# A change to a kernel

A Trainium2 kernel in raw Bass. Each change is traced through the code before it is run; then its result is given, and at the end why.

## The inputs

From the reference program:

~~~python
kernel_name = 'mk_hybrid_d1_jaxref_r8_9f1d19'
~~~

The reference program's inputs, by name, type and shape:

~~~text
L0_attn_a_x: float32 [4, 512, 256]
L0_attn_a_Wq: float32 [256, 256]
L0_attn_a_bq: float32 [256]
L0_attn_a_Wk: float32 [256, 256]
L0_attn_a_bk: float32 [256]
L0_attn_a_Wv: float32 [256, 256]
L0_attn_a_bv: float32 [256]
L0_attn_a_Wo: float32 [256, 256]
L0_attn_a_bo: float32 [256]
L0_attn_b_Wv: float32 [256, 256]
L0_attn_b_Wg: float32 [256, 256]
L0_attn_b_bg: float32 [256]
L0_attn_b_Wq: float32 [256, 256]
L0_attn_b_bq: float32 [256]
L0_attn_b_Wo: float32 [256, 256]
L0_ffn_W1: float32 [1024, 256]
L0_ffn_W2: float32 [256, 1024]
L0_ffn_W3: float32 [1024, 256]
~~~

## The kernel

This version passes the check below. Parts that the changes do not touch are left out, as marked.

~~~python
from contextlib import ExitStack
import concourse.bass as bass
from concourse import mybir
F32 = mybir.dt.float32
F32R = mybir.dt.float32r
ALU = mybir.AluOpType
ACT = mybir.ActivationFunctionType
AX = mybir.AxisListType
P = 128
BATCH, SEQ, D = 4, 512, 256
HEADS, HD = 16, 16
HID = 1024
TT = SEQ // P
KD = D // P
GROUPS = 4
GH = HEADS // GROUPS
FT = HID // P
SLOTS = GROUPS * TT * GH
AHEAD = 25
TURN = 15
OUT_PE, OUT_ADD = (5, 10), (9, 14)
LN_PE = (18, 20)
STAT_AT, NORM_AT = (40, 41, 42, 43), (53, 54, 55, 56)
LN_LATER = 42
QK_PE, QK_OUT, RING_IN = (21, 25, 29, 33), (25, 29, 33, 37), (26, 30, 34, 49)
V_PE, V_PLACE = (38, 42), (48, 49, 57)
QUIET = (SLOTS - AHEAD + 3) // 4 * 4
SPLIT_AT = (41, 42, 43, 44, 45, 46, 47, 54, 57, 59, 61, 63)
OUT_SLOT = 2
LAG = 2
QROWS = 4 * HD
MROW = 96
DMA = 16
EPS = 1e-5
DECAY = 0.95
MSCALE = float((1.0 - DECAY) ** 0.5)
QI, KI = 0, 1
def build(nc, x, wq, wk, wv, wo, bqk_d, bv, bo, mv_, mg, mq, bgq_d, mo, w1, w2, w3, ident_d, had_d, out):
    ctx = ExitStack()
    with ctx:
        def sb(name, shape, dt=F32):
            return ctx.enter_context(nc.sbuf_tensor(name, shape, dt))
        def sem(name):
            return ctx.enter_context(nc.semaphore(name))
        X = sb("X", [P, BATCH * TT, D])
        XNs = sb("XNs", [P, TT, D])
        xf = sb("xf", [P, KD, SEQ])
        xTh = sb("xTh", [P, 2, KD, SEQ], F32R)
        xTl = sb("xTl", [P, 2, KD, SEQ], F32R)
        ring = sb("ring", [P, GROUPS, 2, GH, SEQ], F32R)
        PR = sb("PR", [P, 8, SEQ])
        Vp = sb("Vp", [P, TT, HEADS, 2 * HD])
        vst = sb("vst", [P, TT, D])
        qf = sb("qf", [P, 2, SEQ])
        qh = sb("qh", [P, 2, SEQ], F32R)
        ql = sb("ql", [P, 2, SEQ], F32R)
        OT = sb("OT", [P, SEQ // 32, 32])
# ... lines 58 to 63 left out
        WOh = sb("WOh", [P, GROUPS, D], F32R)
        WOl = sb("WOl", [P, GROUPS, D], F32R)
        bqk = sb("bqk", [P, 4])
# ... lines 67 to 79 left out
        eps = sb("eps", [P, BATCH * TT])
        mhalf = sb("mhalf", [P, BATCH * TT])
        decay = sb("decay", [P, 1])
        spare = sb("spare", [P, 1])
        credit = sb("credit", [P, 1])
        PS = ctx.enter_context(nc.psum_tensor("PS", [P, 8, SEQ], F32))
        OB, MB = PS[:, 6, :], PS[:, 7, :]
        qscr = nc.dram_tensor("qk_scratch", [BATCH, 2, 2, 2, HD, HEADS // 2, SEQ], F32, kind="Internal").ap()
        mscr = nc.dram_tensor("max_scratch", [GROUPS, 2 * GH * TT, P // 32, 32], F32, kind="Internal").ap()
        wscr = nc.dram_tensor("weight_scratch", [4, P, KD * HID], F32, kind="Internal").ap()
        W_UP, W_LIN, W_DOWN, W_MEM = range(4)
        def parts(slot):
            v = ring[:, slot, :, :, :].rearrange("p a h n -> p a (h n)")
            return v[:, 0, :], v[:, 1, :]
        def quarter(slot, i):
            return tuple(v[:, i * SEQ:(i + 1) * SEQ] for v in parts(slot))
        x_in = [sem(f"x_in{b}") for b in range(BATCH)]
        wqk_in, wv_in, wo_in, bias_in, ident_in, const_in = (sem(n) for n in ("wqk_in", "wv_in", "wo_in", "bias_in",
                                                                          "ident_in", "const_in"))
        w2_in = sem("w2_in")
        fill_in = [sem(f"fill_in{g}") for g in range(GROUPS)]
        zero_done, one_done, pool_init, whi_done, wlo_done, had_ready, had_copied, fly_done = (
            sem(n) for n in ("zero_done", "one_done", "pool_init", "whi_done", "wlo_done", "had_ready",
                             "had_copied", "fly_done"))
        bst_done, mom_done, veps_done, rstd_done, xns_ready, lnT_ready, x_f, x_hi, x_lo = (
            sem(n) for n in ("bst_done", "mom_done", "veps_done", "rstd_done", "xns_ready", "lnT_ready", "x_f", "x_hi",
                             "x_lo"))
        qk_ready, qk_f, qk_hi, qk_lo, v_ready, v_copied, vp_ready, bo_added = (
            sem(n) for n in ("qk_ready", "qk_f", "qk_hi", "qk_lo", "v_ready", "v_copied", "vp_ready", "bo_added"))
        scr_out = [sem("scr_out0"), sem("scr_out1")]
        ring_in = [sem(f"ring_in{g}") for g in range(GROUPS)]
        s1_ready, max_done, mh_done, ml_done, mt_ready, mscr_out = (
            sem(n) for n in ("s1_ready", "max_done", "mh_done", "ml_done", "mt_ready", "mscr_out"))
        mrow_in = [sem(f"mrow_in{g}") for g in range(GROUPS)]
        st_ready, exp_done, av_done, ot_done, rec_done, otn_done, aof_ready, aoh_done, aol_done, wo_ready, x_done = (
            sem(n) for n in ("st_ready", "exp_done", "av_done", "ot_done", "rec_done", "otn_done", "aof_ready",
                             "aoh_done", "aol_done", "wo_ready", "x_done"))
        scr_w = [sem(f"scr_w{g}") for g in range(4)]
        w_in = [sem(f"w_in{g}") for g in range(4)]
        lhi_done, llo_done, mem_hi, mem_lo = (sem(n) for n in ("lhi_done", "llo_done", "mem_hi", "mem_lo"))
        g_ready, u_ready, sg_done, hf_done, hh_done, hl_done, y_ready = (
            sem(n) for n in ("g_ready", "u_ready", "sg_done", "hf_done", "hh_done", "hl_done", "y_ready"))
        bg_ready, bq_ready, bv_ready, bsg_done, bsq_done, bst2_done, scan_done, load_done, lh_done, ll_done = (
            sem(n) for n in ("bg_ready", "bq_ready", "bv_ready", "bsg_done", "bsq_done", "bst2_done", "scan_done",
                             "load_done", "lh_done", "ll_done"))
        out_done = sem("out_done")
        def windows(eng, slot, tail):
            for k in range(TURN):
                slot(0, k, True, False)
            with eng.Fori(0, BATCH - 1) as b:
                for k in range(TURN, SLOTS):
                    slot(b, k, False, False)
                for k in range(TURN):
                    slot(b + 1, k, False, False)
            for k in range(TURN, SLOTS):
                slot(BATCH - 1, k, False, True)
            tail(BATCH)
        block = ctx.enter_context(nc.Block())
        @block.sync
        def _(sp):
# ... lines 140 to 146 left out
            sp.dma_start(ident[:, :], ident_d).then_inc(ident_in, DMA)
            sp.dma_start(bqk[:, :], bqk_d).then_inc(bias_in, DMA)
            sp.dma_start(PR[:, 0:4, :].rearrange("p a (u n) -> p (a u) n", n=D),
                         w2.rearrange("(f p) n -> p f n", p=P)).then_inc(w2_in, DMA)
            sp.dma_start(had[:, :], had_d).then_inc(w2_in, DMA)
            sp.dma_start(vst[:, :, :], wo.rearrange("g p n -> p g n")).then_inc(wo_in, DMA)
            def constant_rows(g):
                sp.dma_start(ring[QROWS:MROW, g, :, :, :].rearrange("p a h n -> p (a h) n").bitcast(F32),
                             OTn[0:MROW - QROWS, :, :].rearrange("p a c -> p (a c)").unsqueeze(1)
                             .broadcast_to([MROW - QROWS, 2 * GH, SEQ])).then_inc(fill_in[g], DMA)
                sp.dma_start(ring[MROW:MROW + 2, g, KI, :, :].bitcast(F32),
                             AOf[0:2, :].unsqueeze(1).broadcast_to([2, GH, SEQ])).then_inc(fill_in[g], DMA)
# ... lines 159 to 166 left out
            def scratch_out(b, n):
                sp.wait_ge(qk_lo, 4 * b + n + 1)
                mt, qk = n // 2, n % 2
                for part, t in ((0, qh), (1, ql)):
                    sp.dma_start(qscr[b, qk, part, mt, :, :, :].rearrange("r h n -> (r h) n"),
                                 t[:, n % 2, :].bitcast(F32)).then_inc(scr_out[n % 2], DMA)
            def ring_load(b, g, only=None):
                mt, h0 = g // 2, GH * (g % 2)
                for qk in (QI, KI) if only is None else (only,):
                    sp.wait_ge(scr_out[qk], 2 * DMA * (2 * b + mt + 1))
                    for a in range(2):
                        dst = ring[32 * a:32 * a + 32, g, qk, :, :].rearrange("p h n -> p (h n)").bitcast(F32)
                        if qk == QI:
                            src = qscr[b, qk, a, mt, :, h0:h0 + GH, :].rearrange("r h n -> r (h n)")
                            src = src.unsqueeze(0).broadcast_to([2, HD, GH * SEQ])
                        else:
                            src = qscr[b, qk, :, mt, :, h0:h0 + GH, :].rearrange("a r h n -> a r (h n)")
                        sp.dma_start(dst, src).then_inc(ring_in[g], DMA)
            def max_rows(b, g):
                sp.wait_ge(mt_ready, 4 * b + g + 1)
                sp.dma_start(mscr[g, :, :, :].rearrange("k c n -> c k n"), mT[:, :]).then_inc(mscr_out, DMA)
                sp.wait_ge(mscr_out, DMA * (4 * b + g + 1))
                sp.dma_start(ring[MROW:MROW + 2, g, QI, :, :].rearrange("p h n -> p (h n)").bitcast(F32),
                             mscr[g, :, :, :].rearrange("(a k) c n -> a (k c n)", a=2)).then_inc(mrow_in[g], DMA)
            def weights_in(w):
                sp.wait_ge(st_ready, SLOTS * (BATCH - 1) + 16 * (w + 1))
                sp.wait_ge(scr_w[w], (4 if w == W_MEM else 1) * DMA)
                sp.dma_start(parts(w)[1].bitcast(F32), wscr[w, :, :]).then_inc(w_in[w], DMA)
            def layout(w, j, k, src):
                sp.dma_start(wscr[w, :, j * SEQ:(j + k) * SEQ].rearrange("p (k n) -> p k n", k=KD),
                             src.rearrange("(k p) n -> p k n", p=P)).then_inc(scr_w[w], DMA)
# ... lines 198 to 211 left out
            def slot(b, k, first, last):
                g, i = k // 16, k % 16
                if k == 1 and not first:
                    sp.wait_ge(st_ready, SLOTS * b)
                    ring_load(b, 3)
                if i == 9 and not (last and g == 3):
                    max_rows(b + (g + 1) // GROUPS, (g + 1) % GROUPS)
                if first and k == 10:
                    layout(W_UP, 0, 4, w1)
                    layout(W_LIN, 0, 4, w3)
                if first and k == TURN - 1:
                    for j, src in enumerate((mv_, mg, mq, mo)):
                        layout(W_MEM, j, 1, src)
                if not last:
                    if k in QK_OUT:
                        scratch_out(b + 1, QK_OUT.index(k))
                    if k in RING_IN:
                        g1, qk = ((0, QI), (0, KI), (1, None), (2, None))[RING_IN.index(k)]
                        sp.wait_ge(st_ready, SLOTS * b + 16 * (g1 + 1))
                        ring_load(b + 1, g1, qk)
                elif k in (19, 33, 49):
                    weights_in(g - 1)
# ... lines 234 to 240 left out
        def _(pe):
            def mm(dst, lhsT, rhs, start, stop):
                return nc.tensor.matmul(dst, lhsT, rhs, start=start, stop=stop, skip_group_check=True)
            def split_mm(dst, pairs, start=True, stop=True):
                n = 3 * len(pairs)
                ops = [(l, r) for ll, lh, rl, rh in pairs for l, r in ((ll, rh), (lh, rl), (lh, rh))]
                for i, (l, r) in enumerate(ops):
                    last = mm(dst, l, r, start and i == 0, stop and i == n - 1)
                return last
            def ln_transpose(L, dt, bank):
                for t in range(TT):
                    last = nc.tensor.transpose(bank[:, t * P:(t + 1) * P], XNs[:, t, dt * P:(dt + 1) * P], ident[:, :])
                last.then_inc(lnT_ready, 1)
            def xt(par, kt):
                return xTl[:, par, kt, :], xTh[:, par, kt, :]
            def project_qk(b, n, part, bank=MB):
                w, m = n % 2, n // 2 * P
                ops = [(1, 1, 0), (1, 1, 1), (0, 1, 0), (0, 1, 1), (0, 0, 0), (0, 0, 1)]
                if n == 0 and part == 2:
                    pe.wait_ge(x_lo, 2 * (b + 1))
                for i in (2 * part, 2 * part + 1):
                    lo, r, kt = ops[i]
                    lhsT = (WAl if lo else WAh)[:, w, kt, m:m + P]
                    last = mm(bank, lhsT, xt(0, kt)[r], i == 0, i == 5)
                if part == 2:
                    last.then_inc(qk_ready, 1)
            def project_v(b, half, part, bank=MB):
                ops = [(t, kt, l, w) for t in range(2) for kt in range(KD) for l, w in ((0, WAh), (1, WAl), (1, WAh))]
                for i in range(4 * part, 4 * part + 4):
                    t, kt, l, w = ops[i]
                    tok = (2 * half + t) * P
                    last = mm(bank[:, t * D:(t + 1) * D], xt(0, kt)[l][:, tok:tok + P], w[:, 2, kt, :],
                              i % 6 == 0, i % 6 == 5)
                if part == 2:
                    last.then_inc(v_ready, 1)
            def out_projection(b, half, part):
                for t in range(2):
                    ts = slice((2 * half + t) * P, (2 * half + t + 1) * P)
                    last = split_mm(MB[:, t * D:(t + 1) * D],
                                    [(AOl[:, part, ts], AOh[:, part, ts], WOl[:, part, :], WOh[:, part, :])],
                                    part == 0 and t == 0, part == GROUPS - 1)
                if part == 3:
                    last.then_inc(wo_ready, 1)
            def score_qk(b, kk, fresh=False, first=False):
                g, i = kk // 16, kk % 16
                j, t = i // TT, i % TT
                if i == 0:
                    pe.wait_ge(ring_in[g], 4 * DMA * (b + 1))
                    if fresh or first:
                        pe.wait_ge(fill_in[g], 2 * DMA)
                if not (fresh and kk < 3):
                    pe.wait_ge(max_done, SLOTS * b + (kk and kk - 2))
                mm(PS[:, 3 + kk % 3, :], ring[0:MROW, g, QI, j, t * P:(t + 1) * P], ring[0:MROW, g, KI, j, :],
                   True, True).then_inc(s1_ready, 1)
            def score_kq(b, k, first):
                g, i = k // 16, k % 16
                if first and k == 0:
                    pe.wait_ge(v_copied, 2)
                kt, j = i // GH, i % GH
                if i == 0:
                    pe.wait_ge(mrow_in[g], DMA * (b + 1))
                if not (first and k < 3):
                    pe.wait_ge(exp_done, SLOTS * b + (k and k - 2))
                mm(PS[:, k % 3, :], ring[0:MROW + 2, g, KI, j, kt * P:(kt + 1) * P], ring[0:MROW + 2, g, QI, j, :],
                   True, True).then_inc(st_ready, 1)
            def weigh_values(b, g, kt, first=False):
                s = 4 * b + g
                pe.wait_ge(exp_done, 16 * s + 4 * kt + 4)
                if kt == 0:
                    pe.wait_ge(vp_ready, s + 1)
                    if not first:
                        pe.wait_ge(ot_done, s)
                for j in range(GH):
                    last = mm(OB[32 * j:32 * j + 32, :], Vp[:, kt, GH * g + j, :], PR[:, (4 * kt + j) % 8, :],
                              kt == 0, kt == TT - 1)
                last.then_inc(av_done, 1)
            pe.wait_ge(ident_in, DMA)
            pe.wait_ge(xns_ready, 1)
            for dt in range(KD):
                ln_transpose(0, dt, PS[:, dt, :])
            pe.wait_ge(wlo_done, 3)
            pe.wait_ge(x_hi, 2)
            for n in range(4):
                if n == 2:
                    pe.wait_ge(w2_in, 2 * DMA)
                    for j in range(FT // 2):
                        last = mm(PS[:, (0, 1, 6, 7)[j], :], had[:, :], PR[:, j, :], True, True)
                    last.then_inc(had_ready, 1)
                for part in range(3):
                    project_qk(0, n, part, PS[:, 2 + n, :])
            pe.wait_ge(had_copied, 1)
            for half in range(2):
                for part in range(3):
                    project_v(0, half, part, PS[:, half, :])
            pe.wait_ge(qk_f, 4)
            for kk in range(AHEAD):
                score_qk(0, kk, True)
            def slot(b, k, first, last):
                g, i = k // 16, k % 16
                score_kq(b, k, first)
                if first and k == TURN - 1:
                    pe.wait_ge(fill_in[GROUPS - 1], 2 * DMA)
                if i % 4 == (2 if last and k >= QUIET else 1):
                    if i > 3:
                        weigh_values(b, g, i // 4 - 1, first and g == 0)
                    elif g:
                        weigh_values(b, g - 1, TT - 1, first and g == 1)
                    elif not first:
                        weigh_values(b - 1, GROUPS - 1, TT - 1)
                kk = k + AHEAD
                if kk < SLOTS:
                    score_qk(b, kk, False, first)
                elif not last:
                    score_qk(b + 1, kk - SLOTS)
                if not first and (OUT_PE[0] <= k < OUT_PE[0] + 4 or OUT_PE[1] <= k < OUT_PE[1] + 4):
                    if k == OUT_PE[0]:
                        pe.wait_ge(aol_done, 4 * b)
                        pe.wait_ge(v_copied, 2 * b + 2)
                    if k == OUT_PE[0] + 3:
                        pe.wait_ge(aol_done, 4 * b + 1)
                    half = int(k >= OUT_PE[1])
                    if k == OUT_PE[1]:
                        pe.wait_ge(x_done, 2 * b - 1)
                    out_projection(b - 1, half, k - OUT_PE[half])
                if k == LN_PE[0] + LN_LATER * last:
                    pe.wait_ge(xns_ready, b + 2)
                    ln_transpose(b + 1, 0, MB)
                if k == LN_PE[1] + LN_LATER * last:
                    pe.wait_ge(x_f, 2 * b + 3)
                    ln_transpose(b + 1, 1, MB)
                if not last:
                    for n, k0 in enumerate(QK_PE):
                        if k == k0 and n == 0:
                            pe.wait_ge(x_hi, 2 * b + 4)
                        elif k == k0:
                            pe.wait_ge(qk_f, 4 * b + 4 + n)
                        if k0 <= k < k0 + 3:
                            project_qk(b + 1, n, k - k0)
                    for half, k0 in enumerate(V_PE):
                        if k == k0 and half == 0:
                            pe.wait_ge(qk_f, 4 * b + 8)
                        elif k == k0:
                            pe.wait_ge(v_copied, 2 * b + 3)
                        if k0 <= k < k0 + 3:
                            project_v(b + 1, half, k - k0)
            def tail(b):
                weigh_values(b - 1, GROUPS - 1, TT - 1)
                pe.wait_ge(x_f, 2 * b + 2)
                pe.wait_ge(max_done, SLOTS * b)
                for g in range(GROUPS):
# ... lines 391 to 399 left out
            windows(pe, slot, tail)
            def ffn_chunk(p, n, f0, par, last, left=None):
                w1h, w1l = (v.rearrange("p (k n) -> p k n", k=KD) for v in parts(W_UP))
                w3h, w3l = (v.rearrange("p (k n) -> p k n", k=KD) for v in parts(W_LIN))
                w2h, w2l = (v.rearrange("p (f n) -> p f n", f=FT) for v in parts(W_DOWN))
                def down(f):
                    if f == 0:
                        pe.wait_ge(x_done, 2 * (n + BATCH))
                    pe.wait_ge(hl_done, FT * f0 + f + 1)
                    for t in range(TT):
                        ts = slice(t * P, (t + 1) * P)
                        last_ = split_mm(PS[:, 4 + t // 2, t % 2 * D:(t % 2 + 1) * D],
                                         [(AOl[:, f % 4, ts], AOh[:, f % 4, ts], w2l[:, f, :], w2h[:, f, :])],
                                         f == 0 and t % 2 == 0, f == FT - 1)
                        if f == FT - 1 and t % 2:
                            last_.then_inc(y_ready, 1)
                pe.wait_ge(x_lo, 2 * (n + BATCH + 1))
                for f in range(FT):
                    fs = slice(f * P, (f + 1) * P)
# ... lines 419 to 432 left out
            def memory_phase():
                wh, wl = (v.rearrange("p (w k n) -> p w k n", w=4, k=KD) for v in parts(W_MEM))
                tiles = ((1, bg_ready), (0, bv_ready), (2, bq_ready))
                def products(par, m, w, x_lo_part, x_hi_part, ready=None):
                    ms_ = slice(m * P, (m + 1) * P)
                    ops = [(wt[:, w, k, ms_], xTh[:, par, k, :]) for k in range(KD) for wt in (wl, wh)] * x_hi_part
                    ops += [(wh[:, w, k, ms_], xTl[:, par, k, :]) for k in range(KD)] * x_lo_part
                    for i, (l, r) in enumerate(ops):
                        last = mm(PS[:, 3 * m + w, :], l, r, i == 0 and x_hi_part, i == len(ops) - 1 and x_lo_part)
                    if ready:
                        last.then_inc(ready, 1)
                def load_out(c, m):
                    pe.wait_ge(ll_done, KD * c + m + 1)
                    for t in range(TT):
                        ts = slice(t * P, (t + 1) * P)
                        last = split_mm(PS[:, 6 + t // 2, t % 2 * D:(t % 2 + 1) * D],
                                        [(AOl[:, m, ts], AOh[:, m, ts], wl[:, 3, m, :], wh[:, 3, m, :])],
                                        m == 0 and t % 2 == 0, m == KD - 1)
                        if m == KD - 1 and t % 2:
                            last.then_inc(y_ready, 1)
                pe.wait_ge(x_lo, 2 * (2 * BATCH + 1))
                for w, ready in tiles:
                    products(0, 0, w, True, True, ready)
                pe.wait_ge(x_done, 4 * BATCH)
                for c in range(BATCH):
                    n = BATCH + c
                    for w, ready in tiles:
                        if w == 2:
                            pe.wait_ge(xns_ready, n + BATCH + 2)
                            for dt in range(KD):
                                ln_transpose(n + 1, dt, PS[:, 6 + dt, :])
                        products(c % 2, 1, w, True, True, ready)
                    pe.wait_ge(x_f, 2 * (n + BATCH + 2))
                    load_out(c, 0)
                    if c < BATCH - 1:
                        pe.wait_ge(x_hi, 2 * (n + BATCH + 2))
                        for w, _ in tiles:
                            products(1 - c % 2, 0, w, False, True)
                    if c < BATCH - 1:
                        load_out(c, 1)
                        pe.wait_ge(x_lo, 2 * (n + BATCH + 2))
                        for w, ready in tiles:
                            products(1 - c % 2, 0, w, True, False, ready)
                return lambda: load_out(BATCH - 1, 1)
            pe.wait_ge(llo_done, 3 * 4)
            with pe.Fori(0, 2) as i:
                for cc in range(2):
                    ffn_chunk(0, 2 * i + cc, 2 * i + cc, cc, False)
            pe.wait_ge(mem_lo, 4)
            last_load_out = memory_phase()
            for c in range(BATCH):
                ffn_chunk(2, 2 * BATCH + c, BATCH + c, c % 2, c == BATCH - 1, last_load_out if c == 0 else None)
        @block.scalar
        def _(act):
            def hi(dst, src, scale=1.0):
                return nc.scalar.activation(dst, src, ACT.Copy, scale=scale)
            def ln_evacuate(L, dt, bank, fresh=False):
                act.wait_ge(lnT_ready, 2 * L + dt + 1)
                if not fresh:
                    act.wait_ge(x_lo, 2 * L - 1 + dt)
                hi(xf[:, dt, :], bank).then_inc(x_f, 1)
            def ln_hi(L, dt, par):
                act.wait_ge(x_f, 2 * L + dt + 1)
                hi(xTh[:, par, dt, :], xf[:, dt, :]).then_inc(x_hi, 1)
            def qk_evacuate(b, n, bank=MB, fresh=False):
                act.wait_ge(qk_ready, 4 * b + n + 1)
                if not fresh:
                    act.wait_ge(qk_lo, 4 * b + n - 1)
                nc.scalar.activation(qf[:, n % 2, :], bank, ACT.Identity, bias=bqk[:, n:n + 1]).then_inc(qk_f, 1)
            def qk_split(b, n, fresh=False):
                act.wait_ge(qk_f, 4 * b + n + 1)
                if not fresh:
                    act.wait_ge(scr_out[n % 2], 2 * DMA * (2 * b + n // 2))
                hi(qh[:, n % 2, :], qf[:, n % 2, :]).then_inc(qk_hi, 1)
            def v_evacuate(b, half, bank=MB, fresh=False):
                act.wait_ge(v_ready, 2 * b + half + 1)
                if not fresh:
                    act.wait_ge(vp_ready, 4 * b)
                hi(vst[:, 2 * half:2 * half + 2, :].rearrange("p t n -> p (t n)"), bank).then_inc(v_copied, 1)
            act.wait_ge(wqk_in, 2 * DMA)
            for i in range(2):
                hi(WAh[:, i, :, :].rearrange("p k n -> p (k n)"), qf[:, i, :]).then_inc(whi_done, 1)
            act.wait_ge(wv_in, DMA)
            hi(WAh[:, 2, :, :].rearrange("p k n -> p (k n)"), xf[:, 0, :]).then_inc(whi_done, 1)
            act.wait_ge(wlo_done, 3)
            for dt in range(KD):
                ln_evacuate(0, dt, PS[:, dt, :], True)
                ln_hi(0, dt, 0)
            act.wait_ge(bias_in, DMA)
            for n in range(4):
                if n == 2:
                    act.wait_ge(had_ready, 1)
                    for j in range(FT // 2):
                        last = hi(PR[:, j, :], PS[:, (0, 1, 6, 7)[j], :], 1.0 / HID ** 0.5)
                    last.then_inc(had_copied, 1)
                qk_evacuate(0, n, PS[:, 2 + n, :], n < 2)
                qk_split(0, n, n < 2)
            act.wait_ge(wo_in, DMA)
            hi(WOh[:, :, :].rearrange("p g n -> p (g n)"), vst[:, :, :].rearrange("p t n -> p (t n)")).then_inc(whi_done, 1)
            act.wait_ge(wlo_done, 4)
            for half in range(2):
                v_evacuate(0, half, PS[:, half, :], True)
            act.wait_ge(fly_done, 3)
            def slot(b, k, first, last):
                g, i = k // 16, k % 16
                act.wait_ge(st_ready, SLOTS * b + k + 1)
                if k % 4 == 0 and not (first and k < 8):
                    act.wait_ge(av_done, 16 * b + k // 4 - 1)
                if k == 4 and first:
                    act.wait_ge(scr_w[W_DOWN], DMA)
                nc.scalar.activation(PR[:, k % 8, :], PS[:, k % 3, :], ACT.Exp, scale=HD ** -0.5).then_inc(exp_done, 1)
                if i == OUT_SLOT + 4 and not (first and g == 0):
                    act.wait_ge(aof_ready, 4 * b + g)
                    hi(AOh[:, (g - 1) % GROUPS, :], AOf[:, :]).then_inc(aoh_done, 1)
                for dt in range(KD):
                    if k == LN_PE[dt] + LN_LATER * last:
                        ln_evacuate(b + 1, dt, MB)
                    if k == LN_PE[dt] + LN_LATER * last + 1:
                        ln_hi(b + 1, dt, 0)
                if not last:
                    for n, k0 in enumerate(QK_PE):
                        if k == k0 + 2:
                            qk_evacuate(b + 1, n)
                        if k == k0 + 3:
                            qk_split(b + 1, n)
                    if k - 2 in V_PE:
                        v_evacuate(b + 1, V_PE.index(k - 2))
            def tail(b):
                act.wait_ge(aof_ready, 4 * b)
                hi(AOh[:, GROUPS - 1, :], AOf[:, :]).then_inc(aoh_done, 1)
            windows(act, slot, tail)
            def ffn_chunk(n, f0, par, last):
                for f in range(FT):
                    act.wait_ge(g_ready, FT * f0 + f + 1)
                    nc.scalar.activation(PR[:, f % 2, :], PS[:, f % 2, :], ACT.Silu).then_inc(sg_done, 1)
                    act.wait_ge(hf_done, FT * f0 + f + 3)
                    hi(AOh[:, f % 4, :], PR[:, 2 + f % 2, :]).then_inc(hh_done, 1)
                    if f == 5 and not last:
                        for dt in range(KD):
                            ln_evacuate(n + BATCH + 1, dt, PS[:, 6 + dt, :])
                            ln_hi(n + BATCH + 1, dt, 1 - par)
            def mem_chunk(n, par):
                c0 = n - BATCH
                def sigmoid(dst, bank, bias, ready, m, done):
                    act.wait_ge(ready, KD * c0 + m + 1)
                    nc.scalar.activation(dst, bank, ACT.Sigmoid, bias=bias).then_inc(done, 1)
                def gate(m):
                    sigmoid(PR[:, m, :], PS[:, 3 * m + 1, :], bgq[:, m:m + 1], bg_ready, m, bsg_done)
                def query(m):
                    sigmoid(PR[:, 2 + m, :], PS[:, 3 * m + 2, :], bgq[:, 2 + m:3 + m], bq_ready, m, bsq_done)
                def load_hi(m):
                    act.wait_ge(load_done, KD * c0 + m + 1)
                    hi(AOh[:, m, :], PR[:, 4 + m, :]).then_inc(lh_done, 1)
                gate(0)
                query(0)
# ... lines 588 to 604 left out
        def _(dve):
            def pause():
                nc.vector.memset(spare[:, :], 0.0)
            def tile_statistics(x_tile, column):
                return nc.vector.bn_stats(bst[:, column, :], X[:, x_tile, :])
            def moments(n0, count, n):
                dve.wait_ge(bst_done, n)
                pause()
                for t in range(count):
                    last = nc.vector.bn_aggr(mom[:, n0 + t, :], bst[:, n0 + t, :])
                last.then_inc(mom_done, 1)
            def statistics(X0, n0, count, n):
                for t in range(count):
                    last = tile_statistics(X0 + t, n0 + t)
                last.then_inc(bst_done, 1)
                moments(n0, count, n)
            def normalise_tile(x_tile, column, t):
                return nc.vector.tensor_scalar(XNs[:, t, :], X[:, x_tile, :], mom[:, bass.ds(column, 1), 0],
                                               rstd[:, bass.ds(column, 1)], ALU.subtract, ALU.mult)
            def normalise(X0, n0, L, fresh=False):
                if not fresh:
                    dve.wait_ge(lnT_ready, 2 * L)
                for t in range(TT):
                    last = normalise_tile(X0 + t, n0 + t, t)
                last.then_inc(xns_ready, 1)
            def lo(dst, src, h):
                return nc.vector.tensor_tensor(dst, src, h.bitcast(F32), ALU.subtract)
            nc.vector.memset(AOf[:, :], 1.0).then_inc(one_done, 1)
            nc.vector.memset(OTn[:, :, :], 0.0).then_inc(zero_done, 1)
            nc.vector.memset(decay[:, :], DECAY)
            dve.wait_ge(x_in[0], DMA)
            statistics(0, 0, TT, 1)
            for i in range(3):
                if i == 2:
                    dve.wait_ge(rstd_done, 1)
                    normalise(0, 0, 0, True)
                dve.wait_ge(whi_done, i + 1)
                raw = xf[:, 0, :] if i == 2 else qf[:, i, :]
                lo(WAl[:, i, :, :].rearrange("p k n -> p (k n)"), raw, WAh[:, i, :, :].rearrange("p k n -> p (k n)"))\
                    .then_inc(wlo_done, 1)
            for dt in range(KD):
                dve.wait_ge(x_hi, dt + 1)
                lo(xTl[:, 0, dt, :], xf[:, dt, :], xTh[:, 0, dt, :]).then_inc(x_lo, 1)
            for n in range(4):
                if n == 2:
                    for b in range(1, BATCH):
                        dve.wait_ge(x_in[b], DMA)
                    statistics(TT, TT, (BATCH - 1) * TT, 2)
                dve.wait_ge(qk_hi, n + 1)
                lo(ql[:, n % 2, :], qf[:, n % 2, :], qh[:, n % 2, :]).then_inc(qk_lo, 1)
            def row_max(b, kk):
                dve.wait_ge(s1_ready, SLOTS * b + kk + 1)
                nc.vector.tensor_reduce(mxr[:, kk // 16 % 2, kk % 16:kk % 16 + 1], PS[:, 3 + kk % 3, :], AX.X, ALU.max)\
                    .then_inc(max_done, 1)
            def split_max(b, g, fresh=False):
                s, m = 4 * b + g, mxr[:, g % 2, :]
                dve.wait_ge(max_done, 16 * s + 16)
                nc.vector.tensor_scalar(ms[:, 0, :].bitcast(F32R), m, -1.0, None, ALU.mult).then_inc(mh_done, 1)
                dve.wait_ge(mh_done, s + 1)
                nc.vector.scalar_tensor_tensor(ms[:, 1, :], m, -1.0, ms[:, 0, :], ALU.mult, ALU.subtract)\
                    .then_inc(ml_done, 1)
            def transpose_max(s, first=False):
                dve.wait_ge(ml_done, s + 1)
                if not first:
                    dve.wait_ge(mscr_out, DMA * s)
                nc.vector.transpose(mT[:, :], ms[:, :, :].rearrange("p a k -> p (a k)")).then_inc(mt_ready, 1)
            def maxima(b, kk, fresh=False):
                row_max(b, kk)
                if kk % 16 == 15:
                    split_max(b, kk // 16)
                    transpose_max(4 * b + kk // 16, fresh)
            for kk in range(AHEAD):
                maxima(0, kk, True)
                if kk == 15:
                    dve.wait_ge(whi_done, 4)
                    lo(WOl[:, :, :].rearrange("p g n -> p (g n)"), vst[:, :, :].rearrange("p t n -> p (t n)"),
                       WOh[:, :, :].rearrange("p g n -> p (g n)")).then_inc(wlo_done, 1)
            def outputs(s, step):
                if step == 0:
                    dve.wait_ge(av_done, 4 * s)
                    nc.vector.transpose(OT[:, :, :].rearrange("p a c -> p (a c)"), OB).then_inc(ot_done, 1)
                elif step == 1:
                    dve.wait_ge(ot_done, s)
                    nc.vector.reciprocal(rec[:, :], OT[:, :, HD]).then_inc(rec_done, 1)
                elif step == 2:
                    dve.wait_ge(otn_done, s)
                    dve.wait_ge(aol_done, s)
                    nc.vector.transpose(AOf[:, :], OTn[:, :, :].rearrange("p a c -> p (a c)")).then_inc(aof_ready, 1)
            def w_split(w, i):
                if i == 0:
                    dve.wait_ge(w_in[w], DMA)
                h, raw = quarter(w, i)
                nc.vector.tensor_copy(h, raw.bitcast(F32)).then_inc(lhi_done, 1)
                if w != W_UP:
                    dve.wait_ge(lhi_done, 4 * w + i + 1)
                    lo(raw, raw.bitcast(F32), h).then_inc(llo_done, 1)
            def add_attention(b, half, bank=MB):
                dve.wait_ge(wo_ready, 2 * b + half + 1)
                dve.wait_ge(bo_added, b + 1)
                v = X[:, bass.ds(TT * b + 2 * half, 2), :].rearrange("p t n -> p (t n)")
                nc.vector.tensor_tensor(v, v, bank, ALU.add).then_inc(x_done, 1)
            def slot(b, k, first, last):
                g, i = k // 16, k % 16
                kk = k + AHEAD
                if k in OUT_ADD and not first:
                    add_attention(b - 1, OUT_ADD.index(k))
                if first and k == TURN - 1:
                    dve.wait_ge(fill_in[GROUPS - 1], 2 * DMA)
                if OUT_SLOT <= i < OUT_SLOT + 3 and not (first and g == 0):
                    outputs(4 * b + g, i - OUT_SLOT)
                if kk < SLOTS:
                    maxima(b, kk)
                elif not last:
                    maxima(b + 1, kk - SLOTS)
                if k == TURN and not last:
                    normalise(TT * (b + 1), TT * (b + 1), b + 1)
                if last:
                    if k in STAT_AT:
                        t = STAT_AT.index(k)
                        if t == 0:
                            dve.wait_ge(x_done, 2 * b)
                        done = tile_statistics(t, t)
                        if t == TT - 1:
                            done.then_inc(bst_done, 1)
                    if k == STAT_AT[-1] + 1:
                        moments(0, TT, 3)
                    if k in NORM_AT:
                        t = NORM_AT.index(k)
                        if t == 0:
                            dve.wait_ge(rstd_done, 3)
                            dve.wait_ge(lnT_ready, 2 * BATCH)
                        done = normalise_tile(t, t, t)
                        if t == TT - 1:
                            done.then_inc(xns_ready, 1)
                if last and k in SPLIT_AT:
                    w_split(*divmod(SPLIT_AT.index(k), 4))
            def tail(b):
                for step in range(3):
                    outputs(4 * b, step)
                for half in range(2):
                    add_attention(b - 1, half, PS[:, (7, 5)[half], :])
            dve.wait_ge(rstd_done, 2)
            windows(dve, slot, tail)
            def prepare(n, X0):
                statistics(X0, 0, TT, n + 4)
            def ffn_chunk(n, f0, c4, X0, last, split_mem=False, prepared=False):
                for f in range(FT):
                    dve.wait_ge(u_ready, FT * f0 + f + 1)
# ... lines 753 to 755 left out
                    dve.wait_ge(hh_done, FT * f0 + f + 1)
                    lo(AOl[:, f % 4, :], PR[:, 2 + f % 2, :], AOh[:, f % 4, :]).then_inc(hl_done, 1)
                    if f == 1 and not last and not prepared:
                        dve.wait_ge(x_done, 2 * (n + BATCH))
# ... lines 760 to 764 left out
                    if split_mem and f == 5:
                        dve.wait_ge(w_in[W_MEM], DMA)
                        h, raw = (v[:, bass.ds(n * SEQ, SEQ)] for v in parts(W_MEM))
                        nc.vector.tensor_copy(h, raw.bitcast(F32)).then_inc(mem_hi, 1)
                    if split_mem and f == 6:
                        dve.wait_ge(mem_hi, n + 1)
                        lo(raw, raw.bitcast(F32), h).then_inc(mem_lo, 1)
                add_output(n, c4, 4)
            def add_output(n, c4, bank):
                for half in range(2):
                    dve.wait_ge(y_ready, 2 * n + half + 1)
                    v = X[:, bass.ds(c4 + 2 * half, 2), :].rearrange("p t n -> p (t n)")
                    nc.vector.tensor_tensor(v, v, PS[:, bank + half, :], ALU.add).then_inc(x_done, 1)
            def mem_chunk(n, c4, X0, X1):
                c0 = n - BATCH
                for m in range(KD):
# ... lines 781 to 795 left out
                    dve.wait_ge(lh_done, KD * c0 + m + 1)
                    lo(AOl[:, m, :], store, AOh[:, m, :]).then_inc(ll_done, 1)
                    if m:
                        dve.wait_ge(x_done, 2 * (n + BATCH))
# ... lines 800 to 802 left out
            def following(i, cc):
                return TT * (2 * i + 1) if cc == 0 else 2 * TT * (1 - i)
# ... lines 805 to 816 left out
        def _(pool):
            def reciprocal_deviation(n0, count, n):
                pool.wait_ge(mom_done, n)
                nc.gpsimd.tensor_tensor(veps[:, n0:n0 + count], mom[:, n0:n0 + count, 1], eps[:, n0:n0 + count], ALU.add)\
                    .then_inc(veps_done, 1)
                pool.wait_ge(veps_done, n)
                nc.gpsimd.tensor_tensor(rstd[:, n0:n0 + count], veps[:, n0:n0 + count], mhalf[:, n0:n0 + count], ALU.pow)\
                    .then_inc(rstd_done, 1)
            def lo(dst, src, h):
                return nc.gpsimd.tensor_tensor(dst, src, h.bitcast(F32), ALU.subtract)
            def x_lo_part(L, dt, par):
                pool.wait_ge(x_hi, 2 * L + dt + 1)
                lo(xTl[:, par, dt, :], xf[:, dt, :], xTh[:, par, dt, :]).then_inc(x_lo, 1)
            def qk_lo_part(b, n):
                pool.wait_ge(qk_hi, 4 * b + n + 1)
                lo(ql[:, n % 2, :], qf[:, n % 2, :], qh[:, n % 2, :]).then_inc(qk_lo, 1)
            def place_values(b, g, fresh=False):
                pool.wait_ge(v_copied, 2 * b + 2)
                if not fresh:
                    pool.wait_ge(av_done, 16 * b + 4 * g - 12)
                cs = slice(g * GH * HD, (g + 1) * GH * HD)
                nc.gpsimd.tensor_tensor(Vp[:, :, GH * g:GH * (g + 1), 0:HD],
                                        vst[:, :, cs].rearrange("p t (h c) -> p t h c", c=HD),
                                        bvt[:, cs].rearrange("p (h c) -> p h c", c=HD).unsqueeze(1)
                                        .broadcast_to([P, TT, GH, HD]), ALU.add).then_inc(vp_ready, 1)
            def divide(s):
                pool.wait_ge(rec_done, s)
                nc.gpsimd.tensor_tensor(OTn[:, :, 0:HD], OT[:, :, 0:HD],
                                        rec[:, :].unsqueeze(2).broadcast_to([P, SEQ // 32, HD]), ALU.mult)\
                    .then_inc(otn_done, 1)
            def output_lo(s, g):
                pool.wait_ge(aoh_done, s)
                lo(AOl[:, g, :], AOf[:, :], AOh[:, g, :]).then_inc(aol_done, 1)
            def add_bo(b):
                v = X[:, bass.ds(TT * b, TT), :]
                nc.gpsimd.tensor_tensor(v, v, bot[:, :].unsqueeze(1).broadcast_to([P, TT, D]), ALU.add).then_inc(bo_added, 1)
            nc.gpsimd.memset(mhalf[:, :], -0.5)
            nc.gpsimd.memset(eps[:, :], EPS).then_inc(pool_init, 1)
            nc.gpsimd.memset(Vp[:, :, :, HD:HD + 1], 1.0).then_inc(pool_init, 1)
            nc.gpsimd.memset(Vp[:, :, :, HD + 1:], 0.0).then_inc(hf_done, 2)
            pool.wait_ge(pool_init, 2)
            reciprocal_deviation(0, TT, 1)
            pool.wait_ge(had_copied, 1)
            for st in range(3):
                r = 1 << st
                src, dst = (PR[:, 4 * h:4 * h + 4, :].rearrange("p a n -> p (a n)")
                            .rearrange("p (m u r) -> p m u r", u=2, r=r * D) for h in (st % 2, 1 - st % 2))
                if st:
                    pool.wait_ge(fly_done, st)
                nc.gpsimd.tensor_tensor(dst[:, :, 0, :], src[:, :, 0, :], src[:, :, 1, :], ALU.add)
                nc.gpsimd.tensor_tensor(dst[:, :, 1, :], src[:, :, 0, :], src[:, :, 1, :], ALU.subtract).then_inc(fly_done, 1)
            pool.wait_ge(const_in, 3 * DMA)
            for g in range(GROUPS):
                place_values(0, g, True)
            reciprocal_deviation(TT, (BATCH - 1) * TT, 2)
            pool.wait_ge(xns_ready, 1)
            add_bo(0)
            def slot(b, k, first, last):
                g, i = k // 16, k % 16
                if first and k == TURN - 1:
                    pool.wait_ge(fill_in[GROUPS - 1], 2 * DMA)
                if i == OUT_SLOT + 1 and not (first and g == 0):
                    divide(4 * b + g)
                if k == OUT_SLOT + 4 and not first:
                    output_lo(4 * b, GROUPS - 1)
                if k == 9 and not first:
                    place_values(b, GROUPS - 1)
                if k == 50 and not last:
                    pool.wait_ge(xns_ready, b + 2)
                    add_bo(b + 1)
                if k == STAT_AT[-1] + 2 and last:
                    reciprocal_deviation(0, TT, 3)
                for dt in range(KD):
                    if k == LN_PE[dt] + LN_LATER * last + 1:
                        x_lo_part(b + 1, dt, 0)
                if k > 16 and i == OUT_SLOT + 4:
                    output_lo(4 * b + k // 16, k // 16 - 1)
                if not last:
                    if k - 3 in QK_PE:
                        qk_lo_part(b + 1, QK_PE.index(k - 3))
                    if k in V_PLACE:
                        place_values(b + 1, V_PLACE.index(k))
                if last and k in SPLIT_AT[:4]:
                    n = SPLIT_AT.index(k)
                    pool.wait_ge(lhi_done, n + 1)
                    h, raw = quarter(W_UP, n)
                    lo(raw, raw.bitcast(F32), h).then_inc(llo_done, 1)
            nc.gpsimd.memset(credit[:, :], 0.0).then_inc(aol_done, 1)
            def tail(b):
                divide(4 * b)
                output_lo(4 * b, GROUPS - 1)
            windows(pool, slot, tail)
            def prepare(n, par):
                reciprocal_deviation(0, TT, n + 4)
                for dt in range(KD):
                    x_lo_part(n + BATCH + 1, dt, 1 - par)
# ... lines 913 to 918 left out
def kernel(**inputs):
# ... lines 920 to 927 left out
    bqk = np.stack([a["attn_a_bq"][order].reshape(KD, P), a["attn_a_bk"][order].reshape(KD, P)], 1).reshape(2 * KD, P).T
# ... lines 929 to 940 left out
    args = {k: nc.dram_tensor(f"in_{k}", v.shape, mb.dt.from_np(v.dtype), kind="ExternalInput").ap()
            for k, v in arrays.items()}
    args["out"] = nc.dram_tensor("out_0", [BATCH, SEQ, D], F32, kind="ExternalOutput").ap()
# ... lines 944 to 947 left out
~~~

## The check

Each version is built for the chip and then run in the instruction-level simulator with its race detector on. The run must end, and the outputs must be finite and agree with the reference within bounds. A version can fail by a data race, a semaphore race, a deadlock, NaN or inf, wrong values, a read of memory that it has not written, or a refusal by the build. The simulator fills memory that was never written with NaN and refuses most reads of bytes that still belong to an earlier tile.

## Change 1, to the kernel above

~~~diff
--- before.py
+++ after.py
@@ -98,6 +98,7 @@
                                                                           "ident_in", "const_in"))
         w2_in = sem("w2_in")
         fill_in = [sem(f"fill_in{g}") for g in range(GROUPS)]
+        wol_done = sem("wol_done")
         zero_done, one_done, pool_init, whi_done, wlo_done, had_ready, had_copied, fly_done = (
             sem(n) for n in ("zero_done", "one_done", "pool_init", "whi_done", "wlo_done", "had_ready",
                              "had_copied", "fly_done"))
@@ -323,6 +324,7 @@
             for n in range(4):
                 if n == 2:
                     pe.wait_ge(w2_in, 2 * DMA)
+                    pe.wait_ge(x_f, 2)
                     for j in range(FT // 2):
                         last = mm(PS[:, (0, 1, 6, 7)[j], :], had[:, :], PR[:, j, :], True, True)
                     last.then_inc(had_ready, 1)
@@ -333,6 +335,7 @@
                 for part in range(3):
                     project_v(0, half, part, PS[:, half, :])
             pe.wait_ge(qk_f, 4)
+            pe.wait_ge(qk_hi, 4)
             for kk in range(AHEAD):
                 score_qk(0, kk, True)
             def slot(b, k, first, last):
@@ -486,23 +489,20 @@
         def _(act):
             def hi(dst, src, scale=1.0):
                 return nc.scalar.activation(dst, src, ACT.Copy, scale=scale)
-            def ln_evacuate(L, dt, bank, fresh=False):
+            def ln_evacuate(L, dt, bank):
                 act.wait_ge(lnT_ready, 2 * L + dt + 1)
-                if not fresh:
-                    act.wait_ge(x_lo, 2 * L - 1 + dt)
+                act.wait_ge(x_lo, 2 * L - 1 + dt)
                 hi(xf[:, dt, :], bank).then_inc(x_f, 1)
             def ln_hi(L, dt, par):
                 act.wait_ge(x_f, 2 * L + dt + 1)
                 hi(xTh[:, par, dt, :], xf[:, dt, :]).then_inc(x_hi, 1)
-            def qk_evacuate(b, n, bank=MB, fresh=False):
+            def qk_evacuate(b, n):
                 act.wait_ge(qk_ready, 4 * b + n + 1)
-                if not fresh:
-                    act.wait_ge(qk_lo, 4 * b + n - 1)
-                nc.scalar.activation(qf[:, n % 2, :], bank, ACT.Identity, bias=bqk[:, n:n + 1]).then_inc(qk_f, 1)
-            def qk_split(b, n, fresh=False):
+                act.wait_ge(qk_lo, 4 * b + n - 1)
+                nc.scalar.activation(qf[:, n % 2, :], MB, ACT.Identity, bias=bqk[:, n:n + 1]).then_inc(qk_f, 1)
+            def qk_split(b, n):
                 act.wait_ge(qk_f, 4 * b + n + 1)
-                if not fresh:
-                    act.wait_ge(scr_out[n % 2], 2 * DMA * (2 * b + n // 2))
+                act.wait_ge(scr_out[n % 2], 2 * DMA * (2 * b + n // 2))
                 hi(qh[:, n % 2, :], qf[:, n % 2, :]).then_inc(qk_hi, 1)
             def v_evacuate(b, half, bank=MB, fresh=False):
                 act.wait_ge(v_ready, 2 * b + half + 1)
@@ -516,8 +516,8 @@
             hi(WAh[:, 2, :, :].rearrange("p k n -> p (k n)"), xf[:, 0, :]).then_inc(whi_done, 1)
             act.wait_ge(wlo_done, 3)
             for dt in range(KD):
-                ln_evacuate(0, dt, PS[:, dt, :], True)
-                ln_hi(0, dt, 0)
+                act.wait_ge(lnT_ready, dt + 1)
+                hi(xTh[:, 0, dt, :], PS[:, dt, :]).then_inc(x_hi, 1)
             act.wait_ge(bias_in, DMA)
             for n in range(4):
                 if n == 2:
@@ -525,11 +525,13 @@
                     for j in range(FT // 2):
                         last = hi(PR[:, j, :], PS[:, (0, 1, 6, 7)[j], :], 1.0 / HID ** 0.5)
                     last.then_inc(had_copied, 1)
-                qk_evacuate(0, n, PS[:, 2 + n, :], n < 2)
-                qk_split(0, n, n < 2)
+                act.wait_ge(qk_ready, n + 1)
+                if n > 1:
+                    act.wait_ge(scr_out[n % 2], 2 * DMA)
+                nc.scalar.activation(qh[:, n % 2, :], PS[:, 2 + n, :], ACT.Identity, bias=bqk[:, n:n + 1]).then_inc(qk_hi, 1)
             act.wait_ge(wo_in, DMA)
             hi(WOh[:, :, :].rearrange("p g n -> p (g n)"), vst[:, :, :].rearrange("p t n -> p (t n)")).then_inc(whi_done, 1)
-            act.wait_ge(wlo_done, 4)
+            act.wait_ge(wol_done, 1)
             for half in range(2):
                 v_evacuate(0, half, PS[:, half, :], True)
             act.wait_ge(fly_done, 3)
@@ -642,7 +644,12 @@
                 raw = xf[:, 0, :] if i == 2 else qf[:, i, :]
                 lo(WAl[:, i, :, :].rearrange("p k n -> p (k n)"), raw, WAh[:, i, :, :].rearrange("p k n -> p (k n)"))\
                     .then_inc(wlo_done, 1)
+            dve.wait_ge(wlo_done, 3)
             for dt in range(KD):
+                dve.wait_ge(lnT_ready, dt + 1)
+                nc.vector.tensor_copy(xf[:, dt, :], PS[:, dt, :]).then_inc(x_f, 1)
+            for dt in range(KD):
+                dve.wait_ge(x_f, dt + 1)
                 dve.wait_ge(x_hi, dt + 1)
                 lo(xTl[:, 0, dt, :], xf[:, dt, :], xTh[:, 0, dt, :]).then_inc(x_lo, 1)
             for n in range(4):
@@ -650,6 +657,13 @@
                     for b in range(1, BATCH):
                         dve.wait_ge(x_in[b], DMA)
                     statistics(TT, TT, (BATCH - 1) * TT, 2)
+                if n == 0:
+                    dve.wait_ge(bias_in, DMA)
+                else:
+                    dve.wait_ge(qk_lo, n)
+                dve.wait_ge(qk_ready, n + 1)
+                nc.vector.tensor_scalar(qf[:, n % 2, :], PS[:, 2 + n, :], bqk[:, n:n + 1], None, ALU.add).then_inc(qk_f, 1)
+                dve.wait_ge(qk_f, n + 1)
                 dve.wait_ge(qk_hi, n + 1)
                 lo(ql[:, n % 2, :], qf[:, n % 2, :], qh[:, n % 2, :]).then_inc(qk_lo, 1)
             def row_max(b, kk):
@@ -675,10 +689,6 @@
                     transpose_max(4 * b + kk // 16, fresh)
             for kk in range(AHEAD):
                 maxima(0, kk, True)
-                if kk == 15:
-                    dve.wait_ge(whi_done, 4)
-                    lo(WOl[:, :, :].rearrange("p g n -> p (g n)"), vst[:, :, :].rearrange("p t n -> p (t n)"),
-                       WOh[:, :, :].rearrange("p g n -> p (g n)")).then_inc(wlo_done, 1)
             def outputs(s, step):
                 if step == 0:
                     dve.wait_ge(av_done, 4 * s)
@@ -865,6 +875,9 @@
                     pool.wait_ge(fly_done, st)
                 nc.gpsimd.tensor_tensor(dst[:, :, 0, :], src[:, :, 0, :], src[:, :, 1, :], ALU.add)
                 nc.gpsimd.tensor_tensor(dst[:, :, 1, :], src[:, :, 0, :], src[:, :, 1, :], ALU.subtract).then_inc(fly_done, 1)
+            pool.wait_ge(whi_done, 4)
+            lo(WOl[:, :, :].rearrange("p g n -> p (g n)"), vst[:, :, :].rearrange("p t n -> p (t n)"),
+               WOh[:, :, :].rearrange("p g n -> p (g n)")).then_inc(wol_done, 1)
             pool.wait_ge(const_in, 3 * DMA)
             for g in range(GROUPS):
                 place_values(0, g, True)
~~~

### Trace

1. The hunks in order.
 - A new semaphore, `wol_done`.
 - PE waits `x_f >= 2` before the four `had` matmuls into banks 0, 1, 6, 7.
 - PE waits `qk_hi >= 4` before the first `score_qk` (banks 3-5).
 - `ln_evacuate`, `qk_evacuate` and `qk_split` lose their `fresh` forms.
 - The ScalarE prologue writes `xTh` straight from `PS[:, dt, :]`.
 - It also writes `qh` straight from `PS[:, 2 + n, :]`, with waits on `qk_ready` and `scr_out`, and then waits `wol_done` in place of `wlo_done >= 4`.
 - The VectorE prologue copies `PS[:, dt, :]` to `xf` and computes `qf` from `PS[:, 2 + n, :]` plus `bqk`.
 - The `WOl` split leaves VectorE's `maxima` loop and goes to GpSimd after the three butterfly stages.

2. Semaphore allocation and `wol_done`. There is one increment, on GpSimd's `lo(WOl...)`, and one printed wait, `act.wait_ge(wol_done, 1)`. The printed semaphores number under the 256 on the core, of which some are reserved. `wlo_done` now ends at 3. The printed waits on it are PE at 3, ScalarE at 3 and VectorE at 3, and the only printed wait at 4 was replaced. Lines 140-146, 159-166 and 198-211 are left out, so a further wait there cannot be judged.

3. Can the `WOl` move deadlock? GpSimd waits `had_copied 1`, runs three stages, then waits `whi_done 4`. ScalarE gives `had_copied` at n = 2 and the fourth `whi_done` after the n loop, before it waits for `wol_done`. GpSimd then gives `wol_done`, ScalarE evacuates V, and `v_copied` reaches 2 for `place_values`. No wait in that chain points backwards.

4. Are `vst` and `WOl` ordered? GpSimd reads `vst` and `WOh` after `whi_done 4`, which ScalarE gave after `wo_in`. ScalarE overwrites `vst` only after `wol_done 1`. PE first reads `WOl` at k = 5 of a later window, long after `pe.wait_ge(v_copied, 2)`, and those increments follow ScalarE's `wol_done` wait. All three operands are in SBUF, so GpSimd may touch them, and `lo` into F32R already serves `AOl`. This move holds.

5. `xf` gets a new writer. It held raw V weights in `xf[:, 0, :]`, read by ScalarE for `WAh[2]` and by VectorE for `WAl[2]`. VectorE's `dve.wait_ge(wlo_done, 3)` covers its own read. The third `lo` had waited `whi_done 3`, so ScalarE's read is covered too. The copy for dt = 0 then waits `lnT_ready 1` and the copy for dt = 1 waits `lnT_ready 2`. The subtraction waits `x_f dt+1` and `x_hi dt+1`. Both operands are written by then.

6. `x_f` is now incremented by VectorE (1, 2) and later by ScalarE (3 upward). Could a wait be met by the wrong increment? ScalarE's third increment needs `lnT_ready 3`, and PE gets that far only after `pe.wait_ge(x_f, 2)` in the prologue. The values 1 and 2 are therefore always VectorE's. `qk_f` is alike: VectorE gives 1 to 4, PE waits `qk_f 4`, and ScalarE's fifth needs `qk_ready 5` from PE after that.

7. `qf`, `qh` and `ql` for n = 0 to 3.
 - n = 0: `bias_in`, `qk_ready 1`, write `qf[0]`, `qk_f 1`, `qk_hi 1`, `lo`, `qk_lo 1`.
 - n = 1: waits `qk_lo 1` and uses slot 1.
 - n = 2: VectorE waits `qk_lo 2`, so the old read of `qf[0]` is finished. ScalarE waits `scr_out[0] >= 32`, both DMAs of n = 0, which SP issued after `qk_lo 1`. So `qh[0]` is free of the DMA and of VectorE's read. VectorE's write of `ql[0]` follows `qk_hi 3`, hence the same 32.
 - n = 3: `qk_lo 3` and `scr_out[1] >= 32`, the same pattern on slot 1.
 - First window: `qk_evacuate(1, 0)` waits `qk_lo 3`, which covers the last read of `qf[0]`.
 `bqk[:, n:n + 1]` is an fp32 `[P, 1]` scalar, and each `tensor_scalar` has one PSUM tensor input. The forms are legal.

8. Rewriting the banks. `had` writes banks 0 and 1 after PE has `x_hi 2` (ScalarE's reads) and `x_f 2` (VectorE's reads). `score_qk` reuses banks 3-5 after `qk_f 4` and `qk_hi 4`. Bank 2 is reused by `score_kq` later on the same PE stream. Every PE write therefore follows both readers.

9. What orders the two readers against each other? For dt = 0, ScalarE runs
 `act.wait_ge(lnT_ready, dt + 1)` then `hi(xTh[:, 0, dt, :], PS[:, dt, :])`,
 and VectorE runs
 `dve.wait_ge(lnT_ready, dt + 1)` then `nc.vector.tensor_copy(xf[:, dt, :], PS[:, dt, :])`.
 Both wait `wlo_done 3` beforehand, and both are released by the same value of `lnT_ready`. VectorE's wait on `x_hi` comes only after both copies. ScalarE's old `x_f` wait is gone. So two engines read bank 0, all 128 partitions and 512 columns, with no edge either way; dt = 1 repeats it on bank 1.

10. The same question for QK. At n = 0 ScalarE waits `qk_ready 1` and reads `PS[:, 2, :]` with the bias. VectorE waits `qk_ready 1` and reads `PS[:, 2, :]` into `qf`. Its `qk_hi` wait follows the read. At n = 1, 2 and 3, banks 3, 4 and 5 repeat it: VectorE's `qk_lo n` concerns the previous piece, and ScalarE's `scr_out` concerns the slot two back. At n = 2, ScalarE's `had` copies and VectorE's statistics shift the times without ordering the two reads.

11. Is read against read harmless? For bytes it would be, since neither changes the bank. The Trainium skill's PSUM page says otherwise for this memory. Two different engines on one bank and 32-partition quadrant in the same cycle collide, ScalarE-read with VectorE-read included. The hardware does not arbitrate, and colliding readers mostly get wrong data. The page asks for a semaphore guard per bank and quadrant. Before the change ScalarE alone read these banks, and the high part came from `xf` or `qf` in SBUF. In the printed code every other PSUM bank is handed to a single reader.

12. Remaining places. VectorE's lost `whi_done 4` wait guarded only the moved split. `row_max` still follows `s1_ready`, and PE issues that after `qk_hi 4`. Of the routines that are partly left out, the printed lines of the tail and FFN use `x_f` and `x_lo` at totals the change does not alter.

13. Weighing. Buffer reuse, semaphore counts and progress all close. What stays open is the unordered pair of readers on banks 0 to 5, first met at `PS[:, 0, :]`. Both engines are released by one increment, so overlap is likely, though timing before the wait could separate them. If the check counts only pairs with a write, the version would pass, because the values themselves are right. The forecast is a PSUM bank conflict between ScalarE and VectorE, with a pass as the serious alternative.

Verdict before the run: it fails with a data race (chance of passing: 45 in 100).

### Result

The version failed with a data race.

~~~text
PsumBankConflict: PSUM bank conflict (core 0): Activation READ(PS) and the earlier DVE READ(PS) both use PSUM bank 0, partitions 0-31, and nothing orders them: the earlier instruction is DVE instruction #20 and engine Activation is only synchronized with DVE instructions through #19.
Prior Instruction I-4243 : DVE TensorCopy wait:S[lnT_ready]>=1 out=[dt.float32@xf_set:[[1024, 128], [1, 512]]] in=[dt.float32@PS_set:[[4096, 128], [1, 512]]]  update:S[x_f]++1
Current Instruction I-3223 : ACT Activation wait:S[lnT_ready]>=1 out=[dt.float32r@xTh_set:[[2048, 128], [1, 512]]] in=[dt.float32@PS_set:[[4096, 128], [1, 512]], 0, 1, 0] func=ActivationFunctionType.Copy  update:S[x_hi]++1
~~~

## Trying a fix

Steps 9 to 11 found this: the message's DVE TensorCopy (I-4243) and Activation (I-3223) both wait `lnT_ready >= 1` and read bank 0 unordered. Bank 1, and banks 2 to 5 under `qk_ready`, need the same repair: VectorE reads each bank after ScalarE.

~~~diff
--- before.py
+++ after.py
@@ -648,8 +648,8 @@
             for dt in range(KD):
                 dve.wait_ge(lnT_ready, dt + 1)
+                dve.wait_ge(x_hi, dt + 1)
                 nc.vector.tensor_copy(xf[:, dt, :], PS[:, dt, :]).then_inc(x_f, 1)
             for dt in range(KD):
                 dve.wait_ge(x_f, dt + 1)
-                dve.wait_ge(x_hi, dt + 1)
                 lo(xTl[:, 0, dt, :], xf[:, dt, :], xTh[:, 0, dt, :]).then_inc(x_lo, 1)
             for n in range(4):
@@ -663,7 +663,7 @@
                     dve.wait_ge(qk_lo, n)
                 dve.wait_ge(qk_ready, n + 1)
+                dve.wait_ge(qk_hi, n + 1)
                 nc.vector.tensor_scalar(qf[:, n % 2, :], PS[:, 2 + n, :], bqk[:, n:n + 1], None, ALU.add).then_inc(qk_f, 1)
                 dve.wait_ge(qk_f, n + 1)
-                dve.wait_ge(qk_hi, n + 1)
                 lo(ql[:, n % 2, :], qf[:, n % 2, :], qh[:, n % 2, :]).then_inc(qk_lo, 1)
             def row_max(b, kk):
~~~

`x_hi` and `qk_hi` rise on completion of ScalarE's reads, so each VectorE read of banks 0 to 5 follows the other reader. ScalarE's `x_hi` and `qk_hi` need only earlier VectorE work, such as `wlo_done 3` or `qk_lo n - 1` through `scr_out`, so no cycle arises. No count changes. The remaining risk is a fault that the first one hid, perhaps a left-out wait on `wlo_done` at 4. A pass is expected. Chance of passing: 87 in 100.

The patched version passed the check.

The run confirms that the six bank pairs no longer conflict; the patched version was not run on a chip. It cures the fault: each VectorE read of PSUM that the change put into the prologue now waits for completion of ScalarE's read of the same product. It gives up the overlap of the two reads and nothing else of the change. The `lnT_ready` and `qk_ready` waits before them are now implied. The left-out `wlo_done` wait that the forecast feared was a guess, and no such fault showed.

## Why change 1 failed

Two engines that only read still need an order on one PSUM bank and quadrant, as the Trainium skill's PSUM page has it. Before the change ScalarE alone read these LN and QK products, and VectorE took `xf` and `qf` from SBUF.

On a chip the outputs could be wrong if the two reads overlap: the page says such reads raise `PSUM_COLLISION` and mostly return wrong data. This kernel on a chip: not run.

The trace in hindsight. The forecast was right. Step 9 decided it, and step 11 named the rule correctly.

Two claims in step 11 are false. "every other PSUM bank is handed to a single reader": `MB`, bank 7, is read by ScalarE in `ln_evacuate` and by VectorE in `add_attention`. "Before the change ScalarE alone read these banks": VectorE's `row_max` already read banks 3 to 5, at `3 + kk % 3`.

The first run settles step 13's doubt whether read pairs count. Step 10's QK pairs on banks 2 to 5 are a second case that the message does not name; the patched version removes them through `qk_hi`.

To carry over. When a change gives one bank and quadrant of PSUM a second reading engine, check that a wait, or a chain of waits, leads from one reader's completion to the other's start: a shared wait on the producer does not give that order, and two reads at once still conflict.
